# A change to a kernel

A Trainium2 kernel in raw Bass. Each change is traced through the code before it is run; then its result is given, and at the end why.

## The inputs

The reference program's inputs, by name, type and shape:

~~~text
x: float32 [64, 128, 128]
adj: float32 [64, 128, 128]
L0_gnn_W: float32 [128, 128]
L0_gnn_a: float32 [256]
L1_gnn_W: float32 [128, 128]
L1_gnn_a: float32 [256]
L2_gnn_W_l: float32 [128, 128]
L2_gnn_W_r: float32 [128, 128]
L2_gnn_w_attn: float32 [16]
L3_gnn_widths: float32 [20]
L3_gnn_offsets: float32 [20]
L3_gnn_w_in2f: float32 [128, 128]
L3_gnn_fw1: float32 [20, 128]
L3_gnn_fb1: float32 [128]
L3_gnn_fw2: float32 [128, 128]
L3_gnn_fb2: float32 [128]
L3_gnn_ow1: float32 [128, 128]
L3_gnn_ob1: float32 [128]
L3_gnn_ow2: float32 [128, 128]
L3_gnn_ob2: float32 [128]
~~~

## The kernel

This version passes the check below. Parts that the changes do not touch are left out, as marked.

~~~python
import math
from contextlib import ExitStack
import concourse.bass as bass
from concourse import mybir
FP32 = mybir.dt.float32
BF16 = mybir.dt.bfloat16
I32 = mybir.dt.int32
ALU = mybir.AluOpType
ACT = mybir.ActivationFunctionType
X = mybir.AxisListType.X
B = 64
N = 128
F = 128
H = 8
FH = F // H
R = 20
SLOPE = 0.2
EPS = 1e-5
LOG2 = math.log(2.0)
CUTOFF = 5.0
CUT0 = 1.0
CUT1 = 0.5 * (math.cos(math.pi / CUTOFF) + 1.0)
QUAD = 4
QUADS = B // QUAD
MASKED = 1.0e30
ROUNDER = 1.5 * 2.0 ** 23
RING = 4
STEPS = 8
LAST_STAGE = 4
X3_KEPT = 16 + 16 * B // 2
HE = FH + 1
TILES = 16
DVE_TILES = [9] * STEPS
ACT_TILES = [2, 1, 2, 1, 2, 1, 2, 1]
class Item:
    def __init__(self, turn, offset, body=RING, total=B):
        self.turn, self.offset, self.body, self.total = turn, offset, body, total
        self.static = isinstance(turn, int)
        self.slot4, self.slot2 = offset % 4, offset % 2
    def there(self):
        return not self.static or 0 <= self.body * self.turn + self.offset < self.total
    def count(self, per_item=1, plus=0):
        return (self.body * per_item) * self.turn + (per_item * self.offset + plus)
    def loads(self, slots=RING):
        return (16 * self.body // slots) * self.turn + 16 * (self.offset // slots + 1)
    def columns(self, width=F):
        start = (self.body * width) * self.turn + width * self.offset
        return slice(start, start + width) if self.static else bass.ds(start, width)
    def pick(self, array):
        if self.static:
            return array[self.body * self.turn + self.offset]
        return array[bass.ds(self.body * self.turn + self.offset, 1)].rearrange("a n f -> (a n) f")
class Chain:
    def __init__(self, semaphore, names, turns):
        self.semaphore, self.names, self.turns = semaphore, names.split(), turns
    def after(self, name, outer, turn=0):
        stages = len(self.names)
        index = 0 if name == "start" else self.names.index(name) + 1
        return (stages * self.turns + 1) * outer + stages * turn + (index + 1)
GRAPH_STAGES = """
    turned0 turned0_kept projected0 h0 scores0 edges0 masked0 max0 probs0 probsT0 probsT0_kept attended0 recip0 weight0
# ... lines 62 to 70 left out
PAIR_STAGES = "added lrelu summed kept"
ROW_STAGES = """
    offset squares exponents rest radial hidden bias abs exp ln softplus ssp filter
    size cosine raised cut weighed messages kept"""
def wait(engine, semaphore, value, most=None):
    if isinstance(value, int):
        if value <= 0:
            return
        if most is not None:
            value = min(value, most)
    engine.wait_ge(semaphore, value)
def build(nc, x, adj, W0, a0, W1, a1, W_l, W_r, w_attn, widths, offsets, w_in2f, fw1, fb1, fw2, fb2,
          ow1, ob1, ow2, ob2, ident_in, heads_in, out):
    ctx = ExitStack()
    with ctx:
        def sb(name, shape, dt=FP32):
            return ctx.enter_context(nc.sbuf_tensor(name, shape, dt))
        def sem(name):
            return ctx.enter_context(nc.semaphore(name))
# ... lines 90 to 114 left out
        filt = sb("filt", [F, 12])
        halves = sb("halves", [N, QUAD])
        epses = sb("epses", [N, QUAD])
        brow = sb("brow", [1, 2, F])
        rowb = sb("rowb", [N, F])
# ... lines 120 to 147 left out
        Z = sb("Z", [F, 2, 4, TILES, N])
# ... lines 149 to 166 left out
        bank = [ctx.enter_context(nc.psum_tensor(f"bank{i}", [128, 512], FP32)) for i in range(8)]
        X0, X1, X2, T = bank[0], bank[1], bank[2], bank[3]
        GL = bank[4:6]
        E = bank[6:8]
# ... lines 171 to 242 left out
        s_e2 = sem("prob2_done")
        s_pT = sem("prob2_transposed")
        s_pC = sem("pT_copied")
        s_at2 = sem("attended2")
        s_rs2 = sem("recip2")
        s_nm2 = sem("att2_done")
        s_act2 = sem("act2_done")
        s_sm2 = sem("sum2_done")
        s_st2 = sem("stats2")
        s_ag2 = sem("var2")
        s_ve2 = sem("var2_eps")
        s_rd2 = sem("rstd2")
        s_x3 = sem("x3_done")
        s_x3k = [sem(f"x3_kept{i}") for i in range(2)]
        s_x3T = sem("x3_adj_transposed")
        s_x3C = sem("x3_adj_copied")
        s_y3 = sem("y3_projected")
        s_y3C = sem("y3_copied")
        s_ag3 = sem("aggregated3")
        s_ys = sem("ysum_done")
        s_agC = sem("agg_kept")
        s_cst = sem("minus_half_set")
        s_bz = sem("out_hidden")
        s_bzb = sem("out_hidden_bias")
        s_ba = sem("out_abs")
        s_be = sem("out_exp")
        s_bl = sem("out_log")
        s_bmx = sem("out_ssp")
        s_bo = sem("out_projected")
        s_xr = sem("out_row_added")
        s_br = sem("out_residual")
        s_bs = sem("out_stats")
        s_bv = sem("out_var")
        s_bve = sem("out_var_eps")
        s_brd = sem("out_rstd")
        s_bnb = sem("out_shift")
        s_by = sem("out_normed")
        s_store = [sem(f"stored{i}") for i in range(4)]
        space = Z[:, :, :, :, :].rearrange("p a b c j -> p (a b c j)")
        def last(k):
            return space[:, k * 4 * QUAD * N:(k + 1) * 4 * QUAD * N].rearrange("p (a n) -> p a n", a=4)
        absz, expz, lnz, ssp, res, fin = (last(k) for k in range(6))
        mom = sb("mom", [N, 4, QUAD, 16])
        block = ctx.enter_context(nc.Block())
        def bcast(ap, shape):
            return ap.to_broadcast(shape)
        hidden = [X0, X1, GL[0], GL[1]]
        outs = [X2, T, E[0], E[1]]
        def in_last_phase(engine, period):
            for turn in range(2):
                for u in range(4):
                    period(turn, u)
            with engine.Fori(2, QUADS // 4) as turn:
                for u in range(4):
                    period(turn, u)
            for u in range(4):
                period(QUADS // 4, u)
        def fours_of(turn, u):
            return (Item(turn, u - k, 4, QUADS) for k in range(5))
        def last_phase_sync(sp):
            def period(turn, u):
                a, b, c, d, e = fours_of(turn, u)
                if e.there():
                    source = fin[:, e.slot4, :].rearrange("p (g f) -> p g f", g=QUAD)
                    if e.static:
                        first = QUAD * (4 * e.turn + e.offset)
                        to = out[first:first + QUAD]
                    else:
                        to = out[bass.ds(QUAD * 4 * e.turn + QUAD * e.offset, QUAD)]
                    wait(sp, s_by, e.count(plus=1))
                    sp.dma_start(to.rearrange("g n f -> n g f"), source).then_inc(s_store[e.slot4], 16)
            in_last_phase(sp, period)
            for k in range(4):
                sp.wait_ge(s_store[k], 16 * QUADS // 4)
        def last_phase_tensor(pe):
            mm = nc.tensor.matmul
            pe.wait_ge(s_agC, B)
            pe.wait_ge(s_e2, 2 * B)
            def period(turn, u):
                a, b, c, d, e = fours_of(turn, u)
                if a.there():
                    mm(hidden[a.slot4][:, :], ow1s[:, :], agg_all[:, a.columns(QUAD * N)], start=True, stop=True)\
                        .then_inc(s_bz, 1)
                if c.there():
                    wait(pe, s_bmx, c.count(plus=1))
                    for g in range(QUAD):
                        ins = mm(outs[c.slot4][:, g * F:(g + 1) * F], ssp[:, c.slot4, g * N:(g + 1) * N], ow2s[:, :],
                                 start=True, stop=True)
                    ins.then_inc(s_bo, 1)
            in_last_phase(pe, period)
        def last_phase_scalar(act):
            A = nc.scalar.activation
            nc.scalar.preload_act_table_set("natural_log_exp_and_others")
            def period(turn, u):
                a, b, c, d, e = fours_of(turn, u)
                def normed(groups):
                    for g in groups:
                        ins = A(fin[:, e.slot4, g * F:(g + 1) * F], res[:, e.slot4, g * F:(g + 1) * F], ACT.Identity,
                                scale=mom[:, e.slot4, g, 9:10], bias=mom[:, e.slot4, g, 10:11])
                    return ins
                if b.there():
                    wait(act, s_bz, b.count(plus=1))
                    wait(act, s_zu, B * STEPS)
                    A(absz[:, b.slot4, :], hidden[b.slot4][:, :], ACT.Abs, bias=vec[:, 6:7]).then_inc(s_ba, 1)
                if e.there():
                    wait(act, s_bnb, e.count(plus=1))
                    wait(act, s_store[e.slot4], e.loads(4) - 16)
                    normed((0,))
                if b.there():
                    wait(act, s_ba, b.count(plus=1))
                    A(expz[:, b.slot4, :], absz[:, b.slot4, :], ACT.Exp, scale=-1.0).then_inc(s_be, 1)
                if e.there():
                    normed((1,))
                if b.there():
                    wait(act, s_be, b.count(plus=1))
                    A(lnz[:, b.slot4, :], expz[:, b.slot4, :], ACT.Ln, bias=1.0).then_inc(s_bl, 1)
                if e.there():
                    normed((2, 3)).then_inc(s_by, 1)
            in_last_phase(act, period)
        def last_phase_vector(dve):
            V = nc.vector
            dve.wait_ge(s_x3k[0], X3_KEPT)
            dve.wait_ge(s_x3k[1], X3_KEPT)
            def period(turn, u):
                a, b, c, d, e = fours_of(turn, u)
                if e.there():
                    wait(dve, s_brd, e.count(plus=1))
                    V.scalar_tensor_tensor(mom[:, e.slot4, :, 10], mom[:, e.slot4, :, 6], -1.0,
                                           mom[:, e.slot4, :, 9], ALU.mult, ALU.mult).then_inc(s_bnb, 1)
                if d.there():
                    wait(dve, s_bo, d.count(plus=1))
                    wait(dve, s_xr, d.count(plus=1))
                    V.tensor_tensor(res[:, d.slot4, :], outs[d.slot4][:, :], x3_all[:, d.columns(QUAD * F)],
                                    ALU.add).then_inc(s_br, 1)
                    wait(dve, s_br, d.count(plus=1))
                    for g in range(QUAD):
                        ins = V.bn_stats(mom[:, d.slot4, g, 0:6], res[:, d.slot4, g * F:(g + 1) * F])
                    ins.then_inc(s_bs, 1)
                    wait(dve, s_bs, d.count(plus=1))
                if c.there():
                    wait(dve, s_bl, c.count(plus=1))
                    V.scalar_tensor_tensor(ssp[:, c.slot4, :], hidden[c.slot4][:, :], vec[:, 8:9], lnz[:, c.slot4, :],
                                           ALU.max, ALU.add).then_inc(s_bmx, 1)
                if d.there():
                    for g in range(QUAD):
                        ins = V.bn_aggr(mom[:, d.slot4, g, 6:8], mom[:, d.slot4, g, 0:6])
                    ins.then_inc(s_bv, 1)
            in_last_phase(dve, period)
        def last_phase_pool(pool):
            G = nc.gpsimd
            pool.wait_ge(s_x3k[0], X3_KEPT)
            pool.wait_ge(s_x3k[1], X3_KEPT)
            def period(turn, u):
                a, b, c, d, e = fours_of(turn, u)
                if b.there():
                    kept = x3_all[:, b.columns(QUAD * F)].rearrange("p (g f) -> p g f", g=QUAD)
                    G.tensor_tensor(kept, kept, bcast(rowb[:, :].rearrange("p (k f) -> p k f", k=1), [N, QUAD, F]),
                                    ALU.add).then_inc(s_xr, 1)
                if d.there():
                    wait(pool, s_bv, d.count(plus=1))
                    G.tensor_tensor(mom[:, d.slot4, :, 8], mom[:, d.slot4, :, 7], epses[:, :], ALU.add)\
                        .then_inc(s_bve, 1)
                    wait(pool, s_bve, d.count(plus=1))
                    G.tensor_tensor(mom[:, d.slot4, :, 9], mom[:, d.slot4, :, 8], halves[:, :], ALU.pow)\
                        .then_inc(s_brd, 1)
            in_last_phase(pool, period)
        s_verdict = sem("verdict_parts")
        s_vsum = sem("verdict_summed")
        s_flag = sem("flag_ready")
        s_gx = sem("general_x_loaded")
        s_ga = sem("general_adj_loaded")
        s_gd = sem("general_rows_loaded")
        s_gout = sem("general_out_stored")
        graph = Chain(sem("general_graph_stages"), GRAPH_STAGES, 1)
        pairs = Chain(sem("general_pair_stages"), PAIR_STAGES, N // 4)
        rows3 = Chain(sem("general_row_stages"), ROW_STAGES, N // 4)
        used = [0]
        def room(cols):
            used[0] += cols
            assert used[0] <= 2 * 4 * TILES * N
            return space[:, used[0] - cols:used[0]]
        g_x = [room(F) for _ in range(5)]
        g_adj, g_adjT, g_xT, g_dst0 = (room(N) for _ in range(4))
        g_h = room(F + 1)
        g_score, g_edge, g_masked, g_prob, g_probT = (room(N) for _ in range(5))
        g_norm, g_mix, g_act, g_sum = (room(F) for _ in range(4))
        g_small = room(64)
        g_gl, g_gr, g_grn = (room(N) for _ in range(3))
        g_pair, g_pairL = room(4 * N), room(4 * N)
        g_e, g_e2 = room(H * N), room(H * N)
        g_none = room(N)
        g_sgn = room(H)
        g_d, g_dif, g_rad, g_z, g_y, g_w = (room(4 * N) for _ in range(6))
        g_turn, g_whole, g_cut = (room(4 * N) for _ in range(3))
        g_yT, g_agg = room(N), room(N)
        g_bias = room(1)
        def four(ap):
            return ap.rearrange("p (q j) -> p q j", j=N)
        def general_sync(sp):
            every_row = adj.rearrange("g i j -> (g i) j")
            with sp.Fori(0, B) as g:
                sp.dma_start(g_x[0], x[bass.ds(g, 1)].rearrange("a n f -> (a n) f")).then_inc(s_gx, 16)
                sp.dma_start(g_adj, adj[bass.ds(g, 1)].rearrange("a n f -> (a n) f")).then_inc(s_ga, 16)
                with sp.Fori(0, N // 4) as i:
                    four_rows = every_row[bass.ds(N * g + 4 * i, 4)].rearrange("(a q) j -> a q j", a=1)
                    sp.wait_ge(rows3.semaphore, rows3.after("start", g, i))
                    sp.dma_start(four(g_d), four_rows.to_broadcast([N, 4, N])).then_inc(s_gd, 16)
                sp.wait_ge(graph.semaphore, graph.after("layer3", g))
                sp.dma_start(out[bass.ds(g, 1)].rearrange("a n f -> (a n) f"), g_x[4]).then_inc(s_gout, 16)
                sp.wait_ge(s_gout, 16 * g + 16)
                sp.sem_inc(graph.semaphore, 1)
        def general_tensor(pe):
            mm = nc.tensor.matmul
            turn = nc.tensor.transpose
            done = graph.semaphore
            with pe.Fori(0, B) as g:
# ... lines 459 to 482 left out
                with pe.Fori(0, N // 4) as i:
                    pe.wait_ge(pairs.semaphore, pairs.after("lrelu", g, i))
                    for k in range(4):
                        ins = mm(X1[:, k * H:(k + 1) * H], g_pairL[:, k * N:(k + 1) * N], g_sgn,
                                 start=True, stop=True)
                    ins.then_inc(pairs.semaphore, 1)
                pe.wait_ge(done, graph.after("pairs", g))
                for h in range(H):
                    ins = turn((X0, X1)[h // 4][:, h % 4 * N:(h % 4 + 1) * N],
                               g_e.rearrange("p (i h) -> p i h", h=H)[:, :, h], ident[:, :])
                ins.then_inc(done, 1)
                pe.wait_ge(done, graph.after("sums2", g))
                for h in range(H):
                    ins = turn((X0, X1)[h // 4][:, h % 4 * N:(h % 4 + 1) * N], g_e2[:, h * N:(h + 1) * N],
                               ident[:, :])
                ins.then_inc(done, 1)
                pe.wait_ge(done, graph.after("probsT2_kept", g))
                for h in range(H):
                    ins = mm(X2[:, h * FH:(h + 1) * FH], g_e[:, h * N:(h + 1) * N], g_grn[:, h * FH:(h + 1) * FH],
                             start=True, stop=True)
                ins.then_inc(done, 1)
                pe.wait_ge(done, graph.after("layer2", g))
                turn(X0[:, 0:N], g_x[3], ident[:, :]).then_inc(done, 1)
# ... lines 506 to 517 left out
        def general_scalar(act):
            A = nc.scalar.activation
            done = graph.semaphore
            with act.Fori(0, B) as g:
                for layer in range(2):
# ... lines 523 to 525 left out
                    act.wait_ge(done, graph.after(f"h{layer}", g))
                    A(g_score, X0[:, 2 * F:2 * F + N], (ACT.Tanh, ACT.Identity)[layer], bias=g_h[:, F:F + 1])\
                        .then_inc(done, 1)
                    act.wait_ge(done, graph.after(f"max{layer}", g))
                    A(g_prob, g_masked, ACT.Exp, bias=g_small[:, 0:1], accum_out=g_small[:, 1:2]).then_inc(done, 1)
                    act.wait_ge(done, graph.after(f"probsT{layer}", g))
                    A(g_probT, X2[:, 0:N], ACT.Copy).then_inc(done, 1)
# ... lines 533 to 538 left out
                with act.Fori(0, N // 4) as i:
                    act.wait_ge(pairs.semaphore, pairs.after("summed", g, i))
                    A(g_e[:, bass.ds(4 * H * i, 4 * H)], X1[:, 0:4 * H], ACT.Copy).then_inc(pairs.semaphore, 1)
                act.wait_ge(done, graph.after("shifted2", g))
                A(g_e, g_e2, ACT.Exp).then_inc(done, 1)
# ... lines 544 to 550 left out
                with act.Fori(0, N // 4) as i:
                    act.wait_ge(rows3.semaphore, rows3.after("rest", g, i))
                    A(g_rad[0:R, :], g_dif[0:R, :], ACT.Exp).then_inc(rows3.semaphore, 1)
                    act.wait_ge(rows3.semaphore, rows3.after("bias", g, i))
                    A(g_y, g_z, ACT.Abs).then_inc(rows3.semaphore, 1)
                    act.wait_ge(rows3.semaphore, rows3.after("abs", g, i))
                    A(g_y, g_y, ACT.Exp, scale=-1.0).then_inc(rows3.semaphore, 1)
                    act.wait_ge(rows3.semaphore, rows3.after("exp", g, i))
                    A(g_y, g_y, ACT.Ln, bias=1.0).then_inc(rows3.semaphore, 1)
                    act.wait_ge(rows3.semaphore, rows3.after("filter", g, i))
                    A(g_turn, g_turn, ACT.Abs).then_inc(rows3.semaphore, 1)
                    act.wait_ge(rows3.semaphore, rows3.after("size", g, i))
                    A(g_turn, g_turn, ACT.Sin, scale=-2.0 * math.pi, bias=g_bias[:, 0:1]).then_inc(rows3.semaphore, 1)
                act.wait_ge(done, graph.after("bias3", g))
                A(g_mix, g_norm, ACT.Abs).then_inc(done, 1)
                act.wait_ge(done, graph.after("abs3", g))
                A(g_mix, g_mix, ACT.Exp, scale=-1.0).then_inc(done, 1)
                act.wait_ge(done, graph.after("exp3", g))
                A(g_mix, g_mix, ACT.Ln, bias=1.0).then_inc(done, 1)
        def general_pool(pool):
            G = nc.gpsimd
            done = graph.semaphore
            with pool.Fori(0, B) as g:
                for layer in range(4):
                    pool.wait_ge(done, graph.after(f"var{layer}", g))
                    G.tensor_tensor(g_small[:, 10:11], g_small[:, 9:10], epses[:, 0:1], ALU.add).then_inc(done, 1)
                    pool.wait_ge(done, graph.after(f"vareps{layer}", g))
                    G.tensor_tensor(g_small[:, 11:12], g_small[:, 10:11], halves[:, 0:1], ALU.pow).then_inc(done, 1)
        def general_vector(dve):
            V = nc.vector
            done = graph.semaphore
            def normalize(g, layer):
                dve.wait_ge(done, graph.after(f"added{layer}", g))
                V.bn_stats(g_small[:, 2:8], g_sum).then_inc(done, 1)
                dve.wait_ge(done, graph.after(f"moments{layer}", g))
                dve.sem_inc(done, 1)
                V.bn_aggr(g_small[:, 8:10], g_small[:, 2:8]).then_inc(done, 1)
                dve.wait_ge(done, graph.after(f"rstd{layer}", g))
                V.tensor_scalar(g_x[layer + 1], g_sum, g_small[:, 8:9], g_small[:, 11:12],
                                ALU.subtract, ALU.mult).then_inc(done, 1)
# ... lines 591 to 595 left out
            with dve.Fori(0, B) as g:
# ... lines 597 to 637 left out
                dve.wait_ge(done, graph.after("projected2_kept", g))
                dve.sem_inc(pairs.semaphore, 1)
                with dve.Fori(0, N // 4) as i:
                    dve.wait_ge(pairs.semaphore, pairs.after("start", g, i))
                    V.tensor_tensor(four(g_pair), bcast(g_gl.rearrange("p (a j) -> p a j", a=1), [F, 4, N]),
                                    bcast(g_gr[:, bass.ds(4 * i, 4)].rearrange("p (a k) -> p a k", k=1), [F, 4, N]),
                                    ALU.add).then_inc(pairs.semaphore, 1)
                    dve.wait_ge(pairs.semaphore, pairs.after("added", g, i))
                    V.scalar_tensor_tensor(g_pairL, g_pair, SLOPE, g_pair, ALU.mult, ALU.max)\
                        .then_inc(pairs.semaphore, 1)
                dve.wait_ge(pairs.semaphore, pairs.after("kept", g, N // 4 - 1))
                dve.sem_inc(done, 1)
                dve.wait_ge(done, graph.after("turned_scores2", g))
                for k in range(2):
# ... lines 652 to 681 left out
                dve.wait_ge(done, graph.after("projected3_kept", g))
                dve.sem_inc(rows3.semaphore, 1)
                with dve.Fori(0, N // 4) as i:
                    step = rows3.semaphore
# ... lines 686 to 689 left out
                    V.tensor_scalar(g_cut, g_d, CUTOFF, None, ALU.is_lt).then_inc(step, 1)
                    dve.wait_ge(step, rows3.after("offset", g, i))
                    V.tensor_tensor(g_dif[0:R, :], g_dif[0:R, :], g_dif[0:R, :], ALU.mult)
                    V.tensor_scalar(g_whole, g_turn, ROUNDER, None, ALU.add).then_inc(step, 1)
# ... lines 694 to 713 left out
                    dve.wait_ge(step, rows3.after("messages", g, i))
                    V.tensor_reduce(g_agg[:, bass.ds(4 * i, 4)], four(g_y), X, ALU.add).then_inc(step, 1)
                dve.wait_ge(rows3.semaphore, rows3.after("kept", g, N // 4 - 1))
                dve.sem_inc(done, 1)
                dve.wait_ge(done, graph.after("hidden3", g))
                V.tensor_scalar(g_norm, X0[:, 0:N], vec[:, 6:7], None, ALU.add).then_inc(done, 1)
                dve.wait_ge(done, graph.after("ln3", g))
                V.scalar_tensor_tensor(g_act, g_norm, 0.0, g_mix, ALU.max, ALU.add).then_inc(done, 1)
                dve.wait_ge(done, graph.after("output3", g))
                V.tensor_tensor(g_sum, X2[:, 0:F], g_x[3], ALU.add).then_inc(done, 1)
                normalize(g, 3)
        def find_verdict(dve):
            V = nc.vector
            dve.wait_ge(s_ck2, B)
            dve.wait_ge(s_lc, B)
            dve.wait_ge(s_xaC, B)
            V.tensor_reduce(verdict[:, 0:1], chk_all[:, :], X, ALU.max)
            V.tensor_reduce(verdict[:, 1:2], sum_all[:, :], X, ALU.min)
            V.tensor_reduce(verdict[:, 2:3], deg_all[:, :], X, ALU.min).then_inc(s_verdict, 1)
            dve.wait_ge(s_verdict, 1)
            V.tensor_scalar(verdict[:, 3:4], verdict[:, 0:1], 0.0, None, ALU.is_gt)
            V.tensor_scalar(verdict[:, 4:6], verdict[:, 1:3], 0.0, None, ALU.is_le).then_inc(s_verdict, 1)
            dve.wait_ge(s_vsum, 1)
            V.tensor_reduce(verdict[0:1, 6:7], X0[0:1, 0:3], X, ALU.add).then_inc(s_verdict, 1)
            dve.wait_ge(s_verdict, 3)
            V.tensor_copy(flag[:, :], verdict[0:1, 6:7]).then_inc(s_flag, 1)
        def sum_verdict(pe):
            pe.wait_ge(s_verdict, 2)
            nc.tensor.matmul(X0[0:1, 0:3], ones[:, 0:1], verdict[:, 3:6], start=True, stop=True).then_inc(s_vsum, 1)
        def where_needed(engine, general):
            engine.wait_ge(s_flag, 1)
            count = engine.value_load(flag[0:1, 0:1])
            with engine.If(count > 0):
                general(engine)
        LOADS = 0
        weights = [(ident[:, :], ident_in), (heads[:, :], heads_in), (w0x[:, 0:F], W0), (w1x[:, 0:F], W1),
                   (raw[:, 0, :], W_l), (raw[:, 1, :], W_r), (win[:, :], w_in2f), (w1f[:, :], fw1),
                   (w2f[:, :], fw2), (ow1s[:, :], ow1), (ow2s[:, :], ow2),
                   (vec[:, 0:1], a0.rearrange("(f k) -> f k", k=1)[0:F]),
                   (vec[:, 1:2], a0.rearrange("(f k) -> f k", k=1)[F:2 * F]),
                   (vec[:, 2:3], a1.rearrange("(f k) -> f k", k=1)[0:F]),
                   (vec[:, 3:4], a1.rearrange("(f k) -> f k", k=1)[F:2 * F]),
                   (vec[:, 4:5], fb1.rearrange("(f k) -> f k", k=1)),
                   (vec[:, 5:6], fb2.rearrange("(f k) -> f k", k=1)),
                   (vec[:, 6:7], ob1.rearrange("(f k) -> f k", k=1)),
                   (radial[:, 0:1], widths.rearrange("(f k) -> f k", k=1)),
                   (radial[:, 1:2], offsets.rearrange("(f k) -> f k", k=1)),
                   (brow[:, 1, :], ob2.rearrange("(k f) -> k f", k=1))]
        weights += [(vec[FH * h:FH * (h + 1), 7:8], w_attn.rearrange("(f k) -> f k", k=1)) for h in range(H)]
        LOADS = len(weights)
        def load_first(sp, g):
            wait(sp, s_sm0, g.count(plus=-3), B)
            sp.dma_start(xin[:, g.slot4, :], g.pick(x)).then_inc(s_x[g.slot4], 16)
            wait(sp, s_ck, g.count(plus=-3), B)
            wait(sp, s_xaT, g.count(plus=-3), B)
            sp.dma_start(adj_a[:, g.slot4, :], g.pick(adj)).then_inc(s_aa[g.slot4], 16)
        @block.sync
        def _(sp):
            for to, source in weights:
                sp.dma_start(to, source).then_inc(s_w, 16)
            for k in range(2):
                sp.sem_inc(s_x3k[k], 16)
            sp.sem_inc(s_x3T, 1)
            def period(fours, u):
                g = Item(fours, u)
                if g.there():
                    load_first(sp, g)
                g = Item(fours, u - 1)
                if g.there():
                    wait(sp, s_x3T, g.count(plus=-2))
                    sp.dma_start(adj_b[:, g.slot4, :], g.pick(adj)).then_inc(s_ab[g.slot4], 16)
                g = Item(fours, u - 4)
                if g.there():
                    wait(sp, s_x3, g.count(plus=1))
                    sp.dma_start(x3_all[:, g.columns()], x3[:, g.slot2, :]).then_inc(s_x3k[g.slot2], 16)
            for u in range(RING):
                period(0, u)
            with sp.Fori(1, B // RING) as fours:
                for u in range(RING):
                    period(fours, u)
            for u in range(LAST_STAGE):
                period(B // RING, u)
            for k in range(2):
                sp.wait_ge(s_x3k[k], X3_KEPT)
            last_phase_sync(sp)
            where_needed(sp, general_sync)
        @block.tensor
        def _(pe):
            mm = nc.tensor.matmul
            pe.wait_ge(s_w, 16 * LOADS)
            nc.tensor.transpose(X0[:, 0:F], w0x[:, 0:F], ident[:, :])
            nc.tensor.transpose(X0[:, F:2 * F], w1x[:, 0:F], ident[:, :]).then_inc(s_wT, 1)
            pe.wait_ge(s_wTC, 1)
            mm(X1[:, 0:2], raw[:, 2, :], vec[:, 0:2], start=True, stop=True)
            mm(X1[:, 2:4], raw[:, 3, :], vec[:, 2:4], start=True, stop=True).then_inc(s_wa, 1)
            pe.wait_ge(s_scl, 1)
            nc.tensor.transpose(X2[:, 0:F], raw[:, 4, :], ident[:, :])
            nc.tensor.transpose(X2[:, F:2 * F], raw[:, 5, :], ident[:, :])
            nc.tensor.transpose(X2[:, 2 * F:3 * F], raw[:, 1, :], ident[:, :]).then_inc(s_wlr, 1)
            pe.wait_ge(s_rad, 1)
            pe.wait_ge(s_ones, 1)
            mm(T[:, 0:2], w1f[:, :], radial[:, 6:8], start=True, stop=True)
            mm(T[0:1, F:2 * F], ones[:, 0:1], ow2s[:, :], start=True, stop=True).then_inc(s_hid, 1)
            pe.wait_ge(s_row, 1)
            mm(X1[:, 0:F], act1[:, 0, :], ow2s[:, :], start=True, stop=False)
            mm(X1[:, 0:F], ones[0:1, :], brow[0:1, 0, :], start=False, stop=True).then_inc(s_row, 1)
            pe.wait_ge(s_ssp, 1)
            mm(T[:, 2:4], w2f[:, :], filt[:, 6:8], start=True, stop=True).then_inc(s_fil, 1)
            pe.wait_ge(s_ready, 1)
            def pair_sums(g, step):
                half, t = step // 4, step % 4
                wait(pe, s_zv, g.count(STEPS, step + 1))
                wait(pe, s_za, g.count(STEPS, step + 1))
                wait(pe, s_zp, g.count(STEPS, step + 1))
                if t == 0:
                    wait(pe, s_e2, g.count(2, half - 1))
                for c in range(4):
                    last = mm(E[half][32 * c:32 * c + 32, :], ssum[:, t, :],
# ... lines 832 to 834 left out
                if t < 3:
                    return
                if half == 0:
                    wait(pe, s_mb, g.count(plus=1))
# ... lines 839 to 845 left out
            def transpose_probs(g, half):
                wait(pe, s_e2, g.count(2, half + 1))
                wait(pe, s_pC, g.count(2, half))
                for q in range(4):
                    last = nc.tensor.transpose(T[:, q * N:(q + 1) * N], prob2[:, half, q, :], ident[:, :])
                last.then_inc(s_pT, 1)
            def period(fours, u):
                a, b, c, d, e = (Item(fours, u - k) for k in range(5))
                if a.there():
                    pe.wait_ge(s_x[a.slot4], a.loads())
                    pe.wait_ge(s_aa[a.slot4], a.loads())
                    wait(pe, s_grx, a.count(plus=-1))
                    nc.tensor.transpose(X0[:, 0:N], xin[:, a.slot4, :], ident[:, :])
                    nc.tensor.transpose(X0[:, N:2 * N], adj_a[:, a.slot4, :], ident[:, :]).then_inc(s_xaT, 1)
                if e.there():
                    wait(pe, s_x3, e.count(plus=1))
                    pe.wait_ge(s_ab[e.slot4], e.loads())
                    wait(pe, s_mx1, e.count(plus=4), B)
                    nc.tensor.transpose(X2[:, 0:N], x3[:, e.slot2, :], ident[:, :])
# ... lines 865 to 943 left out
        def _(act):
            A = nc.scalar.activation
# ... lines 946 to 951 left out
            act.wait_ge(s_soft, 1)
            A(filt[:, 2:4], filt[:, 2:4], ACT.Exp, scale=-1.0).then_inc(s_soft, 1)
            act.wait_ge(s_soft, 2)
            A(filt[:, 4:6], filt[:, 2:4], ACT.Ln, bias=1.0).then_inc(s_soft, 1)
            act.wait_ge(s_ready, 1)
            nc.scalar.preload_act_table_set("exp_and_others")
            def tiles(g, step):
                half, t = step // 4, step % 4
                wait(act, s_zu, g.count(STEPS, step + 1 - STEPS))
                for k in range(DVE_TILES[step], DVE_TILES[step] + ACT_TILES[step]):
                    i = 8 * k + step
                    A(Z[:, half, t, k, :], gl[:, g.slot2, :], ACT.Relu, bias=gr[:, g.slot2, i:i + 1])
            def finish_tiles(g, step):
                half, t = step // 4, step % 4
                first = DVE_TILES[step] + ACT_TILES[step]
                wait(act, s_zp, g.count(STEPS, step + 1))
                A(Z[:, half, t, first:TILES, :], Z[:, half, t, first:TILES, :], ACT.Relu).then_inc(s_za, 1)
            def exps(g, half):
                wait(act, s_mx2, g.count(2, half + 1))
                wait(act, s_pT, g.count(2, half - 1))
                for q in range(4):
                    ins = A(prob2[:, half, q, :], E[half][:, q * N:(q + 1) * N], ACT.Exp,
                            bias=negmax[:, g.slot2, half * 4 + q:half * 4 + q + 1])
                ins.then_inc(s_e2, 1)
            def copy_probs(g, half):
                wait(act, s_pT, g.count(2, half + 1))
                wait(act, s_at2, g.count())
                A(pT[:, :, :, half, :].rearrange("p c q k -> p q c k"),
                  T[:, :].rearrange("p (q c k) -> p q c k", q=4, c=4), ACT.Copy).then_inc(s_pC, 1)
            def period(fours, u):
                a, b, c, d, e = (Item(fours, u - k) for k in range(5))
                on = c.there()
                if d.there():
# ... lines 985 to 996 left out
                if b.there():
                    wait(act, s_d1, b.count(plus=1))
                    A(prob1[:, b.slot2, :], dif1[:, b.slot2, :], ACT.Exp, scale=1.0 - SLOPE,
                      bias=small[:, b.slot2, 23:24]).then_inc(s_e1, 1)
                if e.there():
                    wait(act, s_x3T, e.count(plus=2))
# ... lines 1003 to 1009 left out
                if a.there():
                    wait(act, s_h0, a.count(plus=1))
                    A(tanh0[:, a.slot2, :], X0[:, 256:384], ACT.Tanh,
                      bias=h0[:, a.slot2, F + 1:F + 2]).then_inc(s_th, 1)
                if b.there():
                    wait(act, s_at1, b.count(plus=1))
# ... lines 1016 to 1025 left out
                if e.there():
                    wait(act, s_ag3, e.count(plus=1))
                    A(ysum[:, e.slot2, :], X2[:, 256:257], ACT.Copy, scale=filt[:, 8:9]).then_inc(s_ys, 1)
                if d.there():
                    exps(d, 1)
# ... lines 1031 to 1033 left out
                if e.there():
                    wait(act, s_ys, e.count(plus=1))
                    A(agg_all[:, e.columns()], X2[:, 128:256], ACT.Identity, scale=filt[:, 9:10],
                      bias=ysum[:, e.slot2, :]).then_inc(s_agC, 1)
                if d.there():
                    copy_probs(d, 1)
# ... lines 1040 to 1059 left out
                if a.there():
                    wait(act, s_h1, a.count(plus=1))
                    A(relu1[:, a.slot2, :], X1[:, 256:384], ACT.Relu,
                      bias=h1[:, a.slot2, F + 1:F + 2]).then_inc(s_u1, 1)
                if b.there():
                    wait(act, s_p2, b.count(plus=1))
# ... lines 1066 to 1070 left out
                    A(gr[:, b.slot2, :], X0[:, 0:N], ACT.Copy).then_inc(s_gr, 1)
                    A(ngr[:, b.slot2, :], X0[:, 0:N], ACT.Copy, scale=-1.0).then_inc(s_ngr, 1)
                    A(grx[:, b.slot2, :, 0:FH], X0[:, N:2 * N].rearrange("p (h f) -> p h f", h=H),
                      ACT.Copy).then_inc(s_grx, 1)
                if a.there():
                    wait(act, s_mx1, a.count(plus=1))
                    A(max1[:, a.slot2, :], X1[:, 256:384], ACT.Relu,
                      bias=small[:, a.slot2, 20:21]).then_inc(s_m1, 1)
                if on:
                    finish_tiles(c, 6)
# ... lines 1081 to 1093 left out
        def _(dve):
            V = nc.vector
# ... lines 1096 to 1166 left out
            def tiles(g, step):
                half, t = step // 4, step % 4
                count = DVE_TILES[step]
                wait(dve, s_zu, g.count(STEPS, step + 1 - STEPS))
                minus_gr = ngr[:, g.slot2, :].rearrange("p (i s) -> p i s", s=8)[:, 0:count, step:step + 1]
                V.tensor_tensor(Z[:, half, t, 0:count, :],
                                bcast(GL[g.slot2][:, 0:N].rearrange("p (a j) -> p a j", a=1), [F, count, N]),
                                bcast(minus_gr, [F, count, N]), ALU.max).then_inc(s_zv, 1)
            def moments(g, data, at, s_data, s_stats):
                wait(dve, s_data, g.count(plus=1))
                V.bn_stats(small[:, g.slot2, at:at + 6], data).then_inc(s_stats, 1)
            def variance(g, at, s_var):
                V.bn_aggr(small[:, g.slot2, at + 6:at + 8], small[:, g.slot2, at:at + 6]).then_inc(s_var, 1)
            def period(fours, u):
                a, b, c, d, e = (Item(fours, u - k) for k in range(5))
                on = c.there()
                if on:
# ... lines 1184 to 1186 left out
                if a.there():
                    dve.wait_ge(s_aa[a.slot4], a.loads())
                    wait(dve, s_ck2, a.count(plus=-1))
                    V.scalar_tensor_tensor(chk[:, a.slot2, :], adj_a[:, a.slot4, :], -1.0, adj_a[:, a.slot4, :],
# ... lines 1191 to 1276 left out
                if d.there():
                    wait(dve, s_rd2, d.count(plus=1))
                    wait(dve, s_x3k[d.slot2], d.loads(2))
                    V.tensor_scalar(x3[:, d.slot2, :], sum2[:, d.slot2, :], small[:, d.slot2, 54:55],
                                    small[:, d.slot2, 57:58], ALU.subtract, ALU.mult).then_inc(s_x3, 1)
# ... lines 1282 to 1299 left out
        def _(pool):
            G = nc.gpsimd
# ... lines 1302 to 1304 left out
            def tiles(g, step):
                half, t = step // 4, step % 4
                first = DVE_TILES[step] + ACT_TILES[step]
                wait(pool, s_zu, g.count(STEPS, step + 1 - STEPS))
                minus_gr = ngr[:, g.slot2, :].rearrange("p (i s) -> p i s", s=8)[:, first:TILES, step:step + 1]
                G.tensor_tensor(Z[:, half, t, first:TILES, :], bcast(gl[:, g.slot2:g.slot2 + 1, :], [F, TILES - first, N]),
                                bcast(minus_gr, [F, TILES - first, N]), ALU.subtract).then_inc(s_zp, 1)
            def rstd(g, at, s_var, s_eps, s_rstd):
                wait(pool, s_var, g.count(plus=1))
                G.tensor_tensor(small[:, g.slot2, at + 8:at + 9], small[:, g.slot2, at + 7:at + 8], epses[:, 0:1],
                                ALU.add).then_inc(s_eps, 1)
                wait(pool, s_eps, g.count(plus=1))
                G.tensor_tensor(small[:, g.slot2, at + 9:at + 10], small[:, g.slot2, at + 8:at + 9], halves[:, 0:1],
                                ALU.pow).then_inc(s_rstd, 1)
            def period(fours, u):
                a, b, c, d, e = (Item(fours, u - k) for k in range(5))
                on = c.there()
                if on:
                    wait(pool, s_gl, c.count(plus=1))
                    wait(pool, s_ngr, c.count(plus=1))
                    for step in range(4):
                        tiles(c, step)
                if c.there():
                    pool.wait_ge(s_ab[c.slot4], c.loads())
                    wait(pool, s_sc, c.count(2, -2))
                if a.there():
                    wait(pool, s_e0, a.count(plus=1))
                    wait(pool, s_at0, a.count(plus=-1))
                    G.tensor_tensor(prob0[:, a.slot2, :], exp0[:, a.slot2, :], xa[:, a.slot2, N:2 * N], ALU.mult)\
                        .then_inc(s_pr0, 1)
                if c.there():
                    G.tensor_scalar(maskb[:, c.slot2, :], adj_b[:, c.slot4, :], MASKED, -MASKED, ALU.mult, ALU.add)\
                        .then_inc(s_mb, 1)
                if b.there():
                    rstd(b, 32, s_ag1, s_ve1, s_rd1)
                if on:
                    tiles(c, 4)
                if a.there():
                    rstd(a, 0, s_ag0, s_ve0, s_rd0)
                if on:
                    tiles(c, 5)
                    tiles(c, 6)
                if d.there():
                    rstd(d, 48, s_ag2, s_ve2, s_rd2)
                if on:
                    tiles(c, 7)
# ... lines 1351 to 1359 left out
_INS = ["x", "adj", "L0_gnn_W", "L0_gnn_a", "L1_gnn_W", "L1_gnn_a", "L2_gnn_W_l", "L2_gnn_W_r", "L2_gnn_w_attn",
        "L3_gnn_widths", "L3_gnn_offsets", "L3_gnn_w_in2f", "L3_gnn_fw1", "L3_gnn_fb1", "L3_gnn_fw2", "L3_gnn_fb2",
        "L3_gnn_ow1", "L3_gnn_ob1", "L3_gnn_ow2", "L3_gnn_ob2"]
def kernel(**inputs):
# ... lines 1364 to 1373 left out
    for name, a in arrays.items():
        args.append(nc.dram_tensor(name, a.shape, _mybir.dt.from_np(a.dtype), kind="ExternalInput").ap())
    out = nc.dram_tensor("out_dram", (B, N, F), FP32, kind="ExternalOutput").ap()
    build(nc, *args, out)
    r = _run(nc, [arrays], core_ids=[0])
    return r.results[0]["out_dram"]
~~~

## The check

Each version is built for the chip and then run in the instruction-level simulator with its race detector on. The run must end, and the outputs must be finite and agree with the reference within bounds. A version can fail by a data race, a semaphore race, a deadlock, NaN or inf, wrong values, a read of memory that it has not written, or a refusal by the build. The simulator fills memory that was never written with NaN and refuses most reads of bytes that still belong to an earlier tile.

## Change 1, to the kernel above

~~~diff
--- before.py
+++ after.py
@@ -295,31 +295,31 @@
             with engine.Fori(2, QUADS // 4) as turn:
                 for u in range(4):
                     period(turn, u)
-            for u in range(4):
+            for u in range(5):
                 period(QUADS // 4, u)
         def fours_of(turn, u):
-            return (Item(turn, u - k, 4, QUADS) for k in range(5))
+            return (Item(turn, u - k, 4, QUADS) for k in range(6))
         def last_phase_sync(sp):
             def period(turn, u):
-                a, b, c, d, e = fours_of(turn, u)
-                if e.there():
-                    source = fin[:, e.slot4, :].rearrange("p (g f) -> p g f", g=QUAD)
-                    if e.static:
-                        first = QUAD * (4 * e.turn + e.offset)
+                a, b, c, d, e, f = fours_of(turn, u)
+                if f.there():
+                    source = fin[:, f.slot4, :].rearrange("p (g f) -> p g f", g=QUAD)
+                    if f.static:
+                        first = QUAD * (4 * f.turn + f.offset)
                         to = out[first:first + QUAD]
                     else:
-                        to = out[bass.ds(QUAD * 4 * e.turn + QUAD * e.offset, QUAD)]
-                    wait(sp, s_by, e.count(plus=1))
-                    sp.dma_start(to.rearrange("g n f -> n g f"), source).then_inc(s_store[e.slot4], 16)
+                        to = out[bass.ds(QUAD * 4 * f.turn + QUAD * f.offset, QUAD)]
+                    wait(sp, s_by, f.count(plus=1))
+                    sp.dma_start(to.rearrange("g n f -> n g f"), source).then_inc(s_store[f.slot4], 16)
             in_last_phase(sp, period)
             for k in range(4):
-                sp.wait_ge(s_store[k], 16 * QUADS // 4)
+                sp.wait_ge(s_store[k], 16 + 16 * QUADS // 4)
         def last_phase_tensor(pe):
             mm = nc.tensor.matmul
             pe.wait_ge(s_agC, B)
             pe.wait_ge(s_e2, 2 * B)
             def period(turn, u):
-                a, b, c, d, e = fours_of(turn, u)
+                a, b, c, d, e, f = fours_of(turn, u)
                 if a.there():
                     mm(hidden[a.slot4][:, :], ow1s[:, :], agg_all[:, a.columns(QUAD * N)], start=True, stop=True)\
                         .then_inc(s_bz, 1)
@@ -334,29 +334,29 @@
             A = nc.scalar.activation
             nc.scalar.preload_act_table_set("natural_log_exp_and_others")
             def period(turn, u):
-                a, b, c, d, e = fours_of(turn, u)
+                a, b, c, d, e, f = fours_of(turn, u)
                 def normed(groups):
                     for g in groups:
-                        ins = A(fin[:, e.slot4, g * F:(g + 1) * F], res[:, e.slot4, g * F:(g + 1) * F], ACT.Identity,
-                                scale=mom[:, e.slot4, g, 9:10], bias=mom[:, e.slot4, g, 10:11])
+                        ins = A(fin[:, f.slot4, g * F:(g + 1) * F], res[:, f.slot4, g * F:(g + 1) * F], ACT.Identity,
+                                scale=mom[:, f.slot4, g, 9:10], bias=mom[:, f.slot4, g, 10:11])
                     return ins
                 if b.there():
                     wait(act, s_bz, b.count(plus=1))
                     wait(act, s_zu, B * STEPS)
                     A(absz[:, b.slot4, :], hidden[b.slot4][:, :], ACT.Abs, bias=vec[:, 6:7]).then_inc(s_ba, 1)
-                if e.there():
-                    wait(act, s_bnb, e.count(plus=1))
-                    wait(act, s_store[e.slot4], e.loads(4) - 16)
+                if f.there():
+                    wait(act, s_bnb, f.count(plus=1))
+                    wait(act, s_store[f.slot4], f.loads(4))
                     normed((0,))
                 if b.there():
                     wait(act, s_ba, b.count(plus=1))
                     A(expz[:, b.slot4, :], absz[:, b.slot4, :], ACT.Exp, scale=-1.0).then_inc(s_be, 1)
-                if e.there():
+                if f.there():
                     normed((1,))
                 if b.there():
                     wait(act, s_be, b.count(plus=1))
                     A(lnz[:, b.slot4, :], expz[:, b.slot4, :], ACT.Ln, bias=1.0).then_inc(s_bl, 1)
-                if e.there():
+                if f.there():
                     normed((2, 3)).then_inc(s_by, 1)
             in_last_phase(act, period)
         def last_phase_vector(dve):
@@ -364,14 +364,11 @@
             dve.wait_ge(s_x3k[0], X3_KEPT)
             dve.wait_ge(s_x3k[1], X3_KEPT)
             def period(turn, u):
-                a, b, c, d, e = fours_of(turn, u)
-                if e.there():
-                    wait(dve, s_brd, e.count(plus=1))
-                    V.scalar_tensor_tensor(mom[:, e.slot4, :, 10], mom[:, e.slot4, :, 6], -1.0,
-                                           mom[:, e.slot4, :, 9], ALU.mult, ALU.mult).then_inc(s_bnb, 1)
+                a, b, c, d, e, f = fours_of(turn, u)
                 if d.there():
                     wait(dve, s_bo, d.count(plus=1))
                     wait(dve, s_xr, d.count(plus=1))
+                    wait(dve, s_by, d.count(plus=-3))
                     V.tensor_tensor(res[:, d.slot4, :], outs[d.slot4][:, :], x3_all[:, d.columns(QUAD * F)],
                                     ALU.add).then_inc(s_br, 1)
                     wait(dve, s_br, d.count(plus=1))
@@ -379,6 +376,10 @@
                         ins = V.bn_stats(mom[:, d.slot4, g, 0:6], res[:, d.slot4, g * F:(g + 1) * F])
                     ins.then_inc(s_bs, 1)
                     wait(dve, s_bs, d.count(plus=1))
+                if e.there():
+                    wait(dve, s_brd, e.count(plus=1))
+                    V.scalar_tensor_tensor(mom[:, e.slot4, :, 10], mom[:, e.slot4, :, 6], -1.0,
+                                           mom[:, e.slot4, :, 9], ALU.mult, ALU.mult).then_inc(s_bnb, 1)
                 if c.there():
                     wait(dve, s_bl, c.count(plus=1))
                     V.scalar_tensor_tensor(ssp[:, c.slot4, :], hidden[c.slot4][:, :], vec[:, 8:9], lnz[:, c.slot4, :],
@@ -393,7 +394,7 @@
             pool.wait_ge(s_x3k[0], X3_KEPT)
             pool.wait_ge(s_x3k[1], X3_KEPT)
             def period(turn, u):
-                a, b, c, d, e = fours_of(turn, u)
+                a, b, c, d, e, f = fours_of(turn, u)
                 if b.there():
                     kept = x3_all[:, b.columns(QUAD * F)].rearrange("p (g f) -> p g f", g=QUAD)
                     G.tensor_tensor(kept, kept, bcast(rowb[:, :].rearrange("p (k f) -> p k f", k=1), [N, QUAD, F]),
@@ -773,6 +774,8 @@
                 sp.dma_start(to, source).then_inc(s_w, 16)
             for k in range(2):
                 sp.sem_inc(s_x3k[k], 16)
+            for k in range(4):
+                sp.sem_inc(s_store[k], 16)
             sp.sem_inc(s_x3T, 1)
             def period(fours, u):
                 g = Item(fours, u)
~~~

### Trace

1. The diff, hunk by hunk.
 - `in_last_phase` tail goes from 4 to 5 periods; `fours_of` yields six items.
 - Sync: stores handle `f` instead of `e`; the final `s_store` wait is raised by 16.
 - Tensor and pool: only the unpacking changes.
 - Scalar: `normed`, the `s_bnb` wait and the `s_store` wait move to `f`; the wait is now `f.loads(4)`.
 - Vector: a new `s_by` wait before the write of `res`; the write of `mom[...,10]` moves behind the `s_bs` wait.
 - Start of sync: each `s_store[k]` gets an initial `sem_inc` of 16.

2. Trip count. Let p = 4*turn + u; then a=p, b=p-1, c=p-2, d=p-3, e=p-4, f=p-5. Static turns 0 and 1 give p=0..7, the Fori p=8..15, the tail p=16..20. At p=5 f is 0; at p=20 f is 15. In the Fori every item counts as present: at p=8 f=3, at p=15 a=15, all inside 0..15. In the tail at p=20, e=16 fails `there()` and f=15 passes. Each of the 16 items is handled once per stage. All five last-phase functions unpack six names, so no unpack error arises.

3. Do the `s_store` values still match? `loads(4)` is 16*turn + 16*(offset//4 + 1).
 - p=5 (turn 1, offset -4): 16, the initial increment alone, slot 0, item 0.
 - p=8 (turn 2, offset -5, slot 3): 32 + 16*(-2+1) = 16; item 3 is the first use of slot 3.
 - p=9 (offset -4, slot 0): 32; item 4 needs the store of item 0: 16+16.
 - p=20 (turn 4, offset -1, slot 3): 64; item 15 needs items 3, 7, 11: 16+48.
 The final value per slot is 16 + 4*16 = 80, which is `16 + 16 * QUADS // 4`. The counts fit.

4. Can the wrong increment satisfy an `s_store` wait? The initial 16 comes from sync before any store. The store of item i+4 into a slot is issued only after `s_by` reaches i+5, which follows scalar's wait for the store of item i. So at most one store per semaphore is in flight, and each threshold needs every earlier increment in full. The Trainium skill's DMA page requires the full 16 and warns against two DMAs in flight on one semaphore; that situation does not occur here. The page also says that a DMA semaphore must be 0 at first DMA use, which the initial increment breaks. Is that harmful? The printed `s_x3k[k]` already takes `sp.sem_inc(s_x3k[k], 16)` before DMA increments and is waited on by absolute totals; arithmetic on a monotone counter gives the right thresholds here too.

5. `res`. Writer: vector at p for item p-3, slot shared with item p-7. Last foreign reader: scalar `normed` of item p-7, which now runs at scalar's p-2. The new wait `d.count(plus=-3)` is d-3 = p-6, met when items 0..p-7 are normed. At p=7 (d=4) it is 1, hence item 0 done. At p=8: 4*2 + (-3-3) = 2, d=5, item 1 done. At p=18: 12, d=15, item 11 done. Below d=4 the value is not positive and is skipped, with no earlier use of the slot. The write is ordered.

6. `mom` columns.
 - Column 10: written at p for e=p-4, earlier scalar reader item p-8. The `s_by` wait in the same period covers up to p-7. At p=19 d is absent, but p=18 waited for 12, so item 11, the earlier tenant of item 15's slot, is done.
 - Column 9: pool writes item d after `s_bv` of d, which vector raises after the `s_by` wait covering scalar's read of item d-4. Vector's own read of column 9 for d-4 completed before `s_bnb`, which scalar awaited before that `s_by`.
 - Columns 6 and 7: `bn_aggr` of d follows the `s_brd` wait of d-4 at period p-3 and the completion of its column-10 instruction through the same `s_by` chain.
 - Columns 0:6: the old `bn_aggr` raised `s_bv`, passed through pool to `s_brd`, and vector awaited that at p-3.
 The reads by `normed` follow `s_bnb >= f+1`, which includes pool's `s_brd`. Nothing is read before its writer.

7. Scalar's `s_bnb` wait now concerns f instead of e. Did the stronger wait protect anything else? `lnz` of item p-1 overwrites item p-5, read by vector's `ssp` instruction. Scalar waits `s_bz` for item p-1; tensor issues that matmul after its period p-2, which waited `s_bmx >= p-3`, so `ssp` of p-4 and earlier is done. `expz`: the Ln of p-5 raised `s_bl`, then `s_bmx`, then `s_bz`. `absz`: scalar itself waited `s_be` for p-5. All three close without the old wait.

8. Banks. `hidden[a]` is rewritten by tensor at p after `s_bmx >= p-2` in period p-1: item p-4's reader is done, and scalar's Abs preceded it through `s_bl`. `outs[c]` for item p-2 replaces item p-6; tensor waits for `s_bmx` of p-2, and vector's add of p-6 was awaited by vector through `s_br` before that. `ssp` of p-2 replaces p-6, read by tensor; vector waits `s_bo` for p-3 first. Moving the column-10 instruction does not touch these.

9. Could the new waits form a cycle? Vector at p needs `s_by` of p-7 from scalar's p-2; scalar there needs `s_bnb` of p-7 from vector's p-3. Scalar's p-1, which supplies `s_bl` of p-2 to vector's p, needs `s_bnb` of p-6 from vector's p-2. Pool's `s_brd` of p-4 needs `s_bv` from vector's p-1. Tensor's `s_bo` of p-3 needs `s_bmx` from vector's p-1. Every edge goes to an earlier period. Scalar's store wait at p=20 is for item 11, normed at p=16. No cycle appears.

10. `fin`. Scalar writes after the previous store of the slot landed; sync stores after `s_by >= f+1`, raised by the last of four in-order `normed` instructions. The value computed per item is unchanged. The moved instruction has SBUF operands, immediate -1.0, and the same operands as before.

11. Fallback path. `g_*` buffers reuse `space`. Sync enters it only after all `s_store[k]` reach 80, and its first load into `g_x[0]` follows. Column sums put `g_bias` at column 10953, inside `fin` (10240..12287). Its writer is in general_vector or elsewhere in left-out lines, so its ordering against the last stores cannot be judged here. Likewise any left-out wait on `s_store` cannot be ruled out.

12. Weighing. No printed line yields a fault. The riskiest new accesses are the later read of `res` and `mom` by `normed` against vector's reuse of those slots; `wait(dve, s_by, d.count(plus=-3))` closes that, and `f.loads(4)` with the initial 16 closes `fin`. The remaining doubt is the fallback's unseen lines. The forecast is a pass.

Verdict before the run: it passes the check (chance of passing: 88 in 100).

### Result

The version passed the check.

## Why change 1 passed

A near version failed with a data race:

~~~text
RaceCondition: Single-core race (core 0)
WRITE(Z) without proper synchronization with prior op READ(Z) which is Activation instruction #3222, but this WRITE is only synchronized with Activation instructions through #3221.
Prior Instruction I-2743 : ACT Activation out=[dt.float32@Z_set+10496:[[16384, 128], [1, 128]]] in=[dt.float32@Z_set+8448:[[16384, 128], [1, 128]], dt.float32@mom_set+42:[[256, 128], [1, 1]], dt.float32@mom_set+41:[[256, 128], [1, 1]], 0] func=ActivationFunctionType.Identity 
[cut]
~~~

From that version to this one:

~~~diff
--- before.py
+++ after.py
@@ -314,5 +314,5 @@
             in_last_phase(sp, period)
             for k in range(4):
-                sp.wait_ge(s_store[k], 16 * QUADS // 4)
+                sp.wait_ge(s_store[k], 16 + 16 * QUADS // 4)
         def last_phase_tensor(pe):
             mm = nc.tensor.matmul
@@ -347,5 +347,5 @@
                 if f.there():
                     wait(act, s_bnb, f.count(plus=1))
-                    wait(act, s_store[f.slot4], f.loads(4) - 16)
+                    wait(act, s_store[f.slot4], f.loads(4))
                     normed((0,))
                 if b.there():
@@ -369,4 +369,5 @@
                     wait(dve, s_bo, d.count(plus=1))
                     wait(dve, s_xr, d.count(plus=1))
+                    wait(dve, s_by, d.count(plus=-3))
                     V.tensor_tensor(res[:, d.slot4, :], outs[d.slot4][:, :], x3_all[:, d.columns(QUAD * F)],
                                     ALU.add).then_inc(s_br, 1)
@@ -774,4 +775,6 @@
             for k in range(2):
                 sp.sem_inc(s_x3k[k], 16)
+            for k in range(4):
+                sp.sem_inc(s_store[k], 16)
             sp.sem_inc(s_x3T, 1)
             def period(fours, u):
~~~

Moving `normed` from item e to item f makes scalar read `res` one period later, while vector still overwrites that slot at the old time. In period p vector writes `res` for item p-3; the slot's earlier tenant is item p-7, which scalar now norms in its period p-2.

Before the add, vector's latest tie to scalar's period p-2 is `wait(dve, s_bl, c.count(plus=1))`, met in vector's p-1. That proves the Ln, but `normed((2, 3))` stands after the Ln. In the kernel before the change, item p-7 was normed in scalar's p-3, so this same Ln covered all four groups.

The added `wait(dve, s_by, d.count(plus=-3))` requires s_by ≥ p-6, which the last of the four `normed` instructions of item p-7 raises.

The near version lacks that line. The other differing lines shift the start of `s_store` and all its thresholds by 16, so they order nothing new. Its message shows an Identity reading Z+8448 = 8192+256: `res`, slot 0, group 2, with `mom` columns 10 and 9 (42 = 2·16+10, 41 = 2·16+9). The write is ordered only through #3221, likely the Ln just before #3222. The writer is cut off; likely it is vector's add into `res`.

The deciding rule comes from the code and the message: of that engine's compute instructions, an increment on one proves only its own and the earlier ones, not a later one.

On a chip. No chip run of this version is shown, and a pass in the simulator leaves that open.

The trace in hindsight. Step 5 decided it: the `s_by` value, 1 at p=7, 2 at p=8 and 12 at p=18, recounts correctly. Step 6 rightly extends the same wait to `mom`.

Step 9 is false in "Every edge goes to an earlier period". Tensor's wait on `s_bmx` for c, pool's wait on `s_bv` for d and sync's wait on `s_by` for f are met in the same period. They lead out of vector or scalar, whose waits on other engines reach back to earlier periods, so no cycle follows.

Step 11 rested on left-out lines. The pass removes its doubt for the checked run; whether the fallback branch was taken there is not shown.

To carry over. When a reader in a software pipeline moves a stage later, recheck every ring slot it reads: find the last increment the overwriting engine has awaited, and see whether the moved instructions come before or after it in the reader's program order.
